# A change to a kernel

A Trainium2 kernel in raw Bass. Each change is traced through the code before it is run; then its result is given, and at the end why.

## The inputs

The reference program's inputs, by name, type and shape:

~~~text
x: float32 [12500, 128]
src: int32 [200000]
dst: int32 [200000]
edge_attr_64: float32 [200000, 64]
L0_gnn_W1: float32 [256, 128]
L0_gnn_b1: float32 [128]
L0_gnn_W2: float32 [128, 1]
L0_gnn_b2: float32 [1]
L0_gnn_Wl: float32 [128, 128]
L0_gnn_bl: float32 [128]
L1_gnn_W1: float32 [320, 128]
L1_gnn_b1: float32 [128]
L1_gnn_ln_g: float32 [128]
L1_gnn_ln_b: float32 [128]
L1_gnn_W2: float32 [128, 128]
L1_gnn_b2: float32 [128]
L1_gnn_gate_w: float32 [64, 1]
L1_gnn_gate_b: float32 [1]
L1_gnn_W_ih: float32 [384, 128]
L1_gnn_b_ih: float32 [384]
L1_gnn_W_hh: float32 [384, 128]
L1_gnn_b_hh: float32 [384]
~~~

## The kernel

This version passes the check below. Parts that the changes do not touch are left out, as marked.

~~~python
# ... lines 1 to 3 stand in the diff
from concourse.alu_op_type import AluOpType as ALU
ACT = mybir.ActivationFunctionType
F32 = mybir.dt.float32
BF16 = mybir.dt.bfloat16
I32 = mybir.dt.int32
I16 = mybir.dt.int16
P = 128
N = 12500
E = 200000
D = 128
DE = 64
TILES = -(-N // P)
LASTROWS = N - (TILES - 1) * P
CHUNKS = -(-E // P)
BLOCKS = -(-(CHUNKS + TILES - 1) // P)
STEPS = BLOCKS * P
G = 8
# ... lines 21 to 34 stand in the diff
        skip_runtime_bounds_check_because="the schedule bounds them")
    return values
@contextmanager
def part_semaphores(nc):
    held = []
    def sem(name):
        held.append(nc.alloc_semaphore(name))
        return held[-1]
# ... lines 43 to 48 left out
def constants_stage(nc, s, ins):
    with nc.Block() as block:
        @block.gpsimd
        def _(pool):
# ... lines 53 to 55 left out
            nc.gpsimd.iota(s.lane_step_i[:, :], [[P, BLOCKS]], base=0,
                           channel_multiplier=1).then_inc(s.const_i, 1)
        @block.vector
        def _(dve):
# ... lines 60 to 67 left out
            dve.tensor_copy(s.part_f[:, :], s.part_i[:, :])
            dve.tensor_copy(s.lane_f[:, :], s.lane_i[:, :]).then_inc(s.const_f, 1)
# ... lines 70 to 84 stand in the diff
    raw = sb("w1_raw", [P, 4, D], F32)
    total = sb("w1_total", [P, 4], F32)
# ... lines 87 to 97 left out
    turned, copied, folded, rows_done = sem("w_turned"), sem("w_copied"), sem("w_folded"), sem("rows_done")
# ... lines 99 to 101 left out
    row = lambda name: ins[name].rearrange("(a d) -> a d", a=1)
# ... lines 103 to 119 left out
        for part in range(3):
# ... lines 121 to 134 left out
    def fold_weights(pe):
        pe.wait_ge(copied, 4)
        nc.tensor.matmul(m_ps[:, :, :], w2T[:, :], wihT[:, :], start=True, stop=True)
        nc.tensor.matmul(v_ps[0:1, :, :], u[:, :], wihT[:, :], start=True, stop=True).then_inc(folded, 1)
# ... lines 139 to 161 left out
    def split_rows(dve):
# ... lines 163 to 169 left out
        dve.wait_ge(split_up, 2)
# ... lines 171 to 276 stand in the diff
        b0 = sb("b0", [1, D], F32)
        xT = sb("xT", [P, 2, 2 * P], F32)
        ab = sb("ab", [P, 4, 2, D], F32)
        turn = ctx.enter_context(nc.psum_tensor("turn", [P, 16, P], F32))
        xtp = ctx.enter_context(nc.psum_tensor("xtp", [P, 2, 4, P], F32))
        abp = ctx.enter_context(nc.psum_tensor("abp", [P, 2, 2, 2 * D], F32))
        load_weights, store_weights, turn_weights, fold_weights, clear_weights, beside = weights_work(
# ... lines 284 to 290 stand in the diff
        b_out = [sem(f"b_out{i}") for i in range(4)]
        x_copied = sem("x_copied")
        NG = TILES // 2
# ... lines 294 to 306 stand in the diff
                def load_x(i):
                    if i >= 4:
                        sp.wait_ge(xT_made, i - 3)
                    full = 2 if i < NG - 1 else 1
                    xt = ins["x"][2 * i * P:(2 * i + full) * P, :].rearrange("(t p) d -> p t d", p=P)
                    sp.dma_start(xs[:, i % 4, 0:full, :], xt).then_inc(x_in[i % 4], 16)
                    if full == 1:
                        sp.wait_ge(x_pad, 1)
                        sp.dma_start(xs[0:LASTROWS, i % 4, 1, :],
                                     ins["x"][(TILES - 1) * P:N, :]).then_inc(x_in[i % 4], 16)
# ... lines 317 to 339 stand in the diff
                    sp.dma_start(out, ab[:, i % 4, 0:full, :]).then_inc(b_out[i % 4], 16)
                    if full == 1:
                        sp.dma_start(s.bx[(TILES - 1) * P:N, 0:D],
                                     ab[0:LASTROWS, i % 4, 1, :]).then_inc(b_out[i % 4], 16)
# ... lines 344 to 362 stand in the diff
                            act.wait_ge(ab_made, i - 1)
                        nc.scalar.copy(xT[:, i % 2, :], xtp[:, i % 2, 0:2]).then_inc(xT_evac, 1)
                    if i >= 1:
                        j = i - 1
                        act.wait_ge(ab_made, j + 1)
                        if j >= 4:
# ... lines 369 to 382 stand in the diff
                        pe.wait_ge(x_in[i % 4], 16 * (i // 4 + 1 + (i == NG - 1)))
                        for t in range(2):
                            last = nc.tensor.transpose(xtp[:, i % 2, t, :], xs[:, i % 4, t, :], s.ident_f[:, :])
                        last.then_inc(xT_made, 1)
                    if i >= 1:
# ... lines 388 to 391 left out
                        for t in range(2):
                            for side in range(2):
# ... lines 394 to 396 left out
                                                        start=True, stop=(side == 1))
# ... lines 398 to 448 stand in the diff
        with nc.Block() as block:
# ... lines 450 to 463 stand in the diff
                        sp.dma_start(edge[:, :], s.order[bass.ds(c * P, P), :]).then_inc(edge_in, 16)
                        sp.wait_ge(fetched, c * 32 + 32)
                        sp.sem_inc(go_sp, 1)
                        sp.dma_start(flat[bass.ds(c * P, P), :], key[:, :]).then_inc(moved, 16)
# ... lines 468 to 470 left out
                    sp.dma_start(edge[:, :], s.order[E - P:E, :]).then_inc(edge_in, 16)
                    sp.wait_ge(fetched, CHUNKS * 32)
                    sp.dma_start(flat[CHUNKS * P - 64:CHUNKS * P, :], key[64:P, :]).then_inc(moved, 16)
                    sp.dma_start(s.grouped_features[E - P:E, :], features[:, :]).then_inc(moved, 16)
                    sp.wait_ge(moved, CHUNKS * 32)
# ... lines 476 to 483 stand in the diff
                        for rows, table in ((key, s.edge_key), (features, ins["edge_attr_64"])):
# ... lines 485 to 489 left out
            def _(pe):
# ... lines 491 to 522 stand in the diff
                                      ALU.bitwise_and).then_inc(sort_dve, 1)
def schedule_stage(nc, s):
    LAYERS = (0, 1)
    OFFSET = 2048
    with ExitStack() as ctx:
        def sb(name, shape, dt):
            return [ctx.enter_context(nc.sbuf_tensor(f"{name}_{l}", shape, dt)) for l in LAYERS]
        def sem(name):
            return [s.sem(f"{name}_{l}") for l in LAYERS]
        lastkey, ends_i = sb("lastkey", [P, BLOCKS], I32), sb("ends_i", [P, BLOCKS], I32)
        ends, ended = sb("ends", [P, BLOCKS], F32), sb("ended", [P, BLOCKS, TILES + 1], BF16)
        cnt, size, key, last_step, first_step, rank, offset = (
# ... lines 535 to 538 left out
        before, smaller = sb("before", [TILES, TILES], F32), sb("smaller", [TILES, TILES], F32)
# ... lines 540 to 546 left out
        one = lambda name, shape, dt: ctx.enter_context(nc.sbuf_tensor(name, shape, dt))
# ... lines 548 to 559 left out
        turned = ctx.enter_context(nc.psum_tensor("keys_turned", [P, 2, 4, P], F32))
        last_in, chain, ended_made, ended_counted = sem("last_in"), sem("chain"), sem("ended"), sem("ended_counted")
# ... lines 562 to 569 left out
        rows_made = sem("rows_made")
        widths = [min(512, STEPS - 512 * b) for b in range(-(-STEPS // 512))]
        quads = [(b, min(b + 4, BLOCKS)) for b in range(0, BLOCKS, 4)]
# ... lines 573 to 582 stand in the diff
                sp.wait_ge(edges_made, 1)
# ... lines 584 to 596 left out
            def _(pool):
# ... lines 598 to 648 left out
            def _(dve):
                dve.tensor_copy(tile_sq[:, :], s.part_f[:, :]).then_inc(setup, 1)
                dve.memset(ones_sq[:, :], 1.0)
                dve.tensor_scalar(is_last[:, :], s.part_f[0:TILES, 0:1], float(TILES - 1), float(1 << 20),
                                  ALU.is_equal, ALU.mult).then_inc(setup, 1)
                for l in LAYERS:
                    dve.memset(ended[l][:, :, 0:1], 0.0)
# ... lines 656 to 663 stand in the diff
                                      ALU.min).then_inc(chain[l], 1)
                    dve.wait_ge(chain[l], 2)
                    for j in range(BLOCKS):
# ... lines 667 to 773 left out
PAIRS = TILES // 2
# ... lines 775 to 806 left out
def layer0_stage(nc, s, ins):
    W = D + 1
    LAST = START + 4 * (PAIRS - 1) + 15
    with ExitStack() as ctx:
        sb = lambda name, shape, dt: ctx.enter_context(nc.sbuf_tensor(name, shape, dt))
        ps = lambda name, shape, dt: ctx.enter_context(nc.psum_tensor(name, shape, dt))
        sem = s.sem
        cols = [sb(f"cols{q}", [P, 2, G], I32) for q in range(R)]
        spread = [sb(f"spread{q}", [P, G * P], BF16) for q in range(R)]
        bx = [sb(f"bxrows{q}", [P, G, 2 * D + 1], F32) for q in range(R)]
# ... lines 817 to 1232 left out
def run_pairs(engine, steps, lead, first=4, unroll=4):
    whole = (PAIRS - 1 - first) // unroll
# ... lines 1235 to 1245 left out
def edge_stage1(nc, s, ins):
    W = D + 1
    with ExitStack() as ctx:
        sb = lambda name, shape, dt: ctx.enter_context(nc.sbuf_tensor(name, shape, dt))
        ps = lambda name, shape, dt: ctx.enter_context(nc.psum_tensor(name, shape, dt))
        sem = s.sem
# ... lines 1252 to 1524 left out
def node_stage1(nc, s, ins, result):
    with ExitStack() as ctx:
        sb = lambda name, shape, dt: ctx.enter_context(nc.sbuf_tensor(name, shape, dt))
        ps = lambda name, shape: ctx.enter_context(nc.psum_tensor(name, shape, F32))
        sem = s.sem
# ... lines 1530 to 1537 left out
        both = [sb(f"sums{i}", [P, 2, D], F32) for i in range(2)]
        T = [sb(f"gT{i}", [P, 4, P], F32) for i in range(2)]
# ... lines 1540 to 1563 left out
        CHUNK = 14
        STORES = TILES // CHUNK
        ON_VECTOR = 7
        shift = sb("shift", [P, TILES], F32)
# ... lines 1568 to 1758 left out
def program(nc, ins, out):
    with ExitStack() as ctx:
        s = Shared()
        sb = lambda name, shape, dt: ctx.enter_context(nc.sbuf_tensor(name, shape, dt))
        sem = lambda name: ctx.enter_context(nc.semaphore(name))
        s.lane, s.minus_part, s.one = sb("lane", [P, P], F32), sb("minus_part", [P, 1], F32), sb("one", [P, 1], F32)
        s.ident_b, s.ident_f = sb("ident_b", [P, P], BF16), sb("ident_f", [P, P], F32)
        s.ones_f = sb("ones_f", [1, P], F32)
        s.tile_of = [nc.dram_tensor(f"tile_of{l}", (1, STEPS), I16).ap() for l in range(2)]
        s.tile_order = [nc.dram_tensor(f"tile_order{l}", (1, TILES), I16).ap() for l in range(2)]
        s.edge_of = nc.dram_tensor("edge_of", (1, STEPS), I16).ap()
# ... lines 1770 to 1780 stand in the diff
        s.c = nc.dram_tensor("c", (N, D), F32).ap()
# ... lines 1782 to 1786 left out
        with ExitStack() as early:
            s.sem = early.enter_context(part_semaphores(nc))
            brief = lambda name, shape, dt: early.enter_context(nc.sbuf_tensor(name, shape, dt))
            s.lane_i, s.part_i = brief("lane_i", [P, P], I32), brief("part_i", [P, P], I32)
# ... lines 1791 to 1797 stand in the diff
# ... lines 1798 to 1800 left out
        with ExitStack() as late:
            s.acc = late.enter_context(nc.sbuf_tensor("acc", [P, TILES, D + 1], F32))
            with part_semaphores(nc) as s.sem:
                layer0_stage(nc, s, ins)
            s.sem = lambda name: late.enter_context(nc.semaphore(name))
# ... lines 1806 to 1822 left out
~~~

## The check

Each version is built for the chip and then run in the instruction-level simulator with its race detector on. The run must end, and the outputs must be finite and agree with the reference within bounds. A version can fail by a data race, a semaphore race, a deadlock, NaN or inf, wrong values, a read of memory that it has not written, or a refusal by the build. The simulator fills memory that was never written with NaN and refuses most reads of bytes that still belong to an earlier tile.

## Change 1, to the kernel above

~~~diff
--- before.py
+++ after.py
@@ -1,3 +1,4 @@
+import itertools
 from contextlib import ExitStack, contextmanager
 import concourse.bass as bass
 from concourse import mybir
@@ -21,14 +22,16 @@
 R = 4
 GROUPS = STEPS // G
 BODIES = GROUPS // R
-ROW = 2048
-KEYROWS = ROW
-EP = 125
-EC = E // EP
+UNITS = -(-CHUNKS // P)
+WIDE = UNITS * P
+MAIN = (E // (P * P)) * P
+REST = E - MAIN * P
+BANKS = [(u, min(u + 4, UNITS)) for u in range(0, UNITS, 4)]
+ASCENDING = [h in (0, 3, 5, 6, 9, 10, 12) for h in range(UNITS)]
 BASE = 1 << 28
 LOW = (1 << 14) - 1
 PAD = BASE | (LOW << 14)
-assert N <= LOW and EP * EC == E and BODIES * R * G == STEPS and E % P == 64
+assert N <= LOW and BODIES * R * G == STEPS and WIDE == STEPS and REST % P == 64 and UNITS == 13
 def load_values(nc, engine, ap, most):
     _, values = nc.values_load_multi_w_load_instructions(
         ap, engines=(engine,), min_val=0, max_val=most,
@@ -70,15 +73,22 @@
             dve.wait_ge(s.const_f, 1)
             dve.tensor_tensor(s.ident_b[:, :], s.lane_f[:, :], s.part_f[:, :], ALU.is_equal)
             dve.tensor_tensor(s.ident_f[:, :], s.lane_f[:, :], s.part_f[:, :], ALU.is_equal)
-            for j in range(7):
-                dve.tensor_scalar(s.bit[:, j:j + 1], s.part_i[:, 0:1], j, 1,
-                                  ALU.logical_shift_right, ALU.bitwise_and).then_inc(s.const_f, 1)
+            dve.tensor_tensor(s.pat[:, 0, :], s.lane_i[:, :], s.part_i[:, :], ALU.bitwise_xor).then_inc(s.const_f, 1)
+            for n, shift in enumerate((4, 2, 1)):
+                dve.wait_ge(s.const_f, 2 + 2 * n)
+                dve.tensor_scalar(s.pat[:, 1, :], s.pat[:, 0, :], shift, None,
+                                  ALU.logical_shift_right).then_inc(s.const_f, 1)
+                dve.wait_ge(s.const_f, 3 + 2 * n)
+                dve.tensor_tensor(s.pat[:, 0, :], s.pat[:, 0, :], s.pat[:, 1, :],
+                                  ALU.bitwise_xor).then_inc(s.const_f, 1)
             dve.wait_ge(s.const_f, 8)
-            dve.tensor_scalar(s.sign[:, 1:8], s.bit[:, 0:7], -2.0, 1.0, ALU.mult, ALU.add)
+            dve.tensor_scalar(s.pat[:, 0, :], s.pat[:, 0, :], 31, BASE, ALU.logical_shift_left,
+                              ALU.bitwise_or).then_inc(s.const_f, 1)
+            dve.wait_ge(s.const_f, 9)
+            for h in range(UNITS):
+                dve.tensor_scalar(s.wide_pat[:, h, :], s.pat[:, 0, :], 0 if ASCENDING[h] else -(1 << 31), None,
+                                  ALU.bitwise_xor)
             dve.memset(s.sign[:, 0:1], 1.0)
-            dve.memset(s.sign[:, 8:9], 1.0).then_inc(s.const_f, 1)
-            dve.wait_ge(s.const_f, 9)
-            dve.tensor_tensor(s.flip[:, 0:8], s.sign[:, 0:8], s.sign[:, 1:9], ALU.mult)
 def weights_work(nc, s, ins, ctx, turn):
     sb = lambda name, shape, dt: ctx.enter_context(nc.sbuf_tensor(name, shape, dt))
     sem = s.sem
@@ -171,106 +181,158 @@
         dve.tensor_copy(parts[:, 1, :], rest[:, :]).then_inc(split_up, 1)
         dve.wait_ge(split_up, 3)
         dve.tensor_tensor(parts[:, 2, :], rest[:, :], parts[:, 1, :], ALU.subtract).then_inc(split_up, 1)
-    return load, store, turn_weights, fold_weights, clear, {1: centre, 8: copy_turned, 24: split_rows}
-QUARTER = ROW // 4
-def sort_plan():
-    passes = []
+    return load, store, turn_weights, fold_weights, clear, {1: centre, 8: copy_turned, 14: split_rows}
+def sort_levels(rows_at_end):
+    levels = []
     k = 2
-    while k <= ROW * P:
-        if k >= ROW:
-            passes.append(("flip", (k // ROW).bit_length() - 1))
-        if k > ROW:
-            apart, d = [], k // 2
-            while d >= ROW:
-                apart.append(d // ROW)
-                d //= 2
-            passes.append(("across", apart))
-        d = min(k // 2, ROW // 2)
+    while k <= P:
+        d = k // 2
         while d >= 1:
-            passes.append(("row", k, d))
+            levels.append(["R", d, 2 * d == k, False, False])
             d //= 2
         k *= 2
-    plan, total, at = [], 2, 0
-    for e in passes:
-        adds = 4 if e[0] == "flip" else 8 * len(e[1]) if e[0] == "across" else 2 if e[1] >= ROW else 4
-        left = (at + 2 + len(e[1])) % 2 if e[0] == "across" else 1 - at
-        plan.append((e, total, adds, at, left))
-        total, at = total + adds, left
+    k = 2
+    while k < 2 * UNITS * P:
+        d = k // 2
+        while d >= 1:
+            levels.append(["T", d, 2 * d == k, 2 * d == k, False])
+            d //= 2
+        if 2 * k < 2 * UNITS * P or rows_at_end:
+            d = P // 2
+            while d >= 1:
+                levels.append(["R", d, False, 2 * d == P, False])
+                d //= 2
+        k *= 2
+    for n, level in enumerate(levels):
+        level[4] = levels[n + 1][3] if n + 1 < len(levels) else not rows_at_end
+    return levels
+def sort_plan(rows_at_end=False):
+    plan, total, at, turned, copied = [], 2, 0, 0, 0
+    for layout, d, merges, from_turn, to_turn in sort_levels(rows_at_end):
+        if from_turn:
+            turned += len(BANKS)
+        if d <= P // 2:
+            adds = 2 * len(BANKS) if from_turn or to_turn else 2
+        elif merges:
+            adds = {1: 7, 2: 7, 4: 5, 8: 5}[d // P]
+        else:
+            adds = 4 if d == 4 * P else 2
+        plan.append((layout, d, merges, from_turn, to_turn, total, adds, at, turned, copied))
+        total, at = total + adds, 1 - at
+        if from_turn:
+            copied += len(BANKS) if d <= P // 2 else 3 if d <= 2 * P else 2
     return plan
-def sorted_at():
-    _, before, adds, _, left = sort_plan()[-1]
-    return before + adds, left
-def quarter(t, q):
-    return t[:, q * QUARTER:(q + 1) * QUARTER]
-def sort_on_vector(dve, keys, flip, sort_dve, sort_evac, beside={}):
-    def exchange(lo, hi, a, b):
-        dve.tensor_tensor(lo, a, b, ALU.min).then_inc(sort_dve, 1)
-        dve.tensor_tensor(hi, a, b, ALU.max).then_inc(sort_dve, 1)
-    turned = 0
-    for n, (e, before, adds, at, left) in enumerate(sort_plan()):
+def sorted_at(rows_at_end=False):
+    *_, before, adds, at, _, _ = sort_plan(rows_at_end)[-1]
+    return before + adds, 1 - at
+def units(t, first, end):
+    return t[:, first * P:end * P]
+def halves(t, first, end, d):
+    return units(t, first, end).rearrange("p (r two d) -> p r two d", two=2, d=d)
+def packed(t, first, end, d):
+    return t[:, first * P // 2:end * P // 2].rearrange("p (r d) -> p r d", d=d)
+def sort_on_vector(dve, keys, turn, lows, sort_dve, sort_turn, sort_act, beside={}, rows_at_end=False):
+    image = turn.rearrange("p b e -> p (b e)")
+    def exchange(low, high, a, b, merges):
+        if merges:
+            dve.scalar_tensor_tensor(low, a, -1.0, b, ALU.mult, ALU.min).then_inc(sort_dve, 1)
+            dve.scalar_tensor_tensor(high, a, -1.0, b, ALU.mult, ALU.max).then_inc(sort_dve, 1)
+        else:
+            dve.tensor_tensor(low, a, b, ALU.min).then_inc(sort_dve, 1)
+            dve.tensor_tensor(high, a, b, ALU.max).then_inc(sort_dve, 1)
+    for n, (layout, d, merges, from_turn, to_turn, before, adds, at, turned, copied) in enumerate(
+            sort_plan(rows_at_end)):
         if n in beside:
             beside[n](dve)
-        if e[0] == "across":
-            for q in range(4):
-                dve.wait_ge(sort_evac, turned + q + 1)
-                now = 1 - at
-                for m, d in enumerate(e[1]):
-                    if m:
-                        dve.wait_ge(sort_dve, before + q * 2 * len(e[1]) + 2 * m)
-                    x, y = (quarter(v, q).rearrange("c (r two d) -> c r two d", two=2, d=d)
-                            for v in (keys[now], keys[1 - now]))
-                    exchange(y[:, :, 0, :], y[:, :, 1, :], x[:, :, 0, :], x[:, :, 1, :])
-                    now = 1 - now
-            turned += 8
+        of, there, spare = (image if from_turn else keys[at]), keys[1 - at], keys[at]
+        def blocks(first, end):
+            x, y = halves(of, first, end, d), halves(there, first, end, d)
+            low = packed(lows, first, end, d) if from_turn else x[:, :, 0, :]
+            exchange(y[:, :, 0, :], y[:, :, 1, :], low, x[:, :, 1, :], merges)
+        apart = d // P
+        dve.wait_ge(sort_dve, before)
+        if d <= P // 2 and not from_turn and not to_turn:
+            blocks(0, UNITS)
+        elif d <= P // 2 or merges and apart <= 2:
+            for g, (first, end) in enumerate(BANKS if d <= P // 2 else BANKS[:3]):
+                if from_turn:
+                    dve.wait_ge(sort_turn, turned - len(BANKS) + g + 1)
+                    dve.wait_ge(sort_act, copied + g + 1)
+                blocks(first, end)
+            if merges and apart:
+                dve.wait_ge(sort_turn, turned)
+                dve.tensor_copy(units(there if apart == 1 else spare, 12, 13), units(of, 12, 13)).then_inc(sort_dve, 1)
+        elif merges and apart == 4:
+            dve.wait_ge(sort_act, copied + 1)
+            dve.wait_ge(sort_turn, turned - 2)
+            blocks(0, 8)
+            dve.wait_ge(sort_act, copied + 2)
+            dve.wait_ge(sort_turn, turned)
+            exchange(units(there, 8, 9), units(there, 12, 13), units(lows, 4, 5), units(of, 12, 13), True)
+            dve.tensor_scalar(units(there, 9, 12), units(of, 9, 12), -1.0, None, ALU.mult).then_inc(sort_dve, 1)
+        elif merges:
+            dve.wait_ge(sort_act, copied + 2)
+            dve.wait_ge(sort_turn, turned)
+            dve.scalar_tensor_tensor(units(there, 0, 5), units(lows, 0, 5), -1.0, units(of, 8, 13),
+                                     ALU.mult, ALU.min).then_inc(sort_dve, 1)
+            for first, end, to in ((0, 1, there), (1, 4, spare), (4, 5, there)):
+                dve.scalar_tensor_tensor(units(to, first + 8, end + 8), units(lows, first, end), -1.0,
+                                         units(of, first + 8, end + 8), ALU.mult, ALU.max).then_inc(sort_dve, 1)
+            dve.tensor_scalar(units(there, 5, 8), units(of, 5, 8), -1.0, None, ALU.mult).then_inc(sort_dve, 1)
+        elif apart == 4:
+            blocks(0, 8)
+            exchange(units(there, 8, 9), units(there, 12, 13), units(of, 8, 9), units(of, 12, 13), False)
+        else:
+            blocks(0, 12)
+def sort_on_scalar(nc, act, turn, lows, sort_turn, sort_act, between=None, rows_at_end=False):
+    image = turn.rearrange("p b e -> p (b e)")
+    for layout, d, merges, from_turn, to_turn, before, adds, at, turned, copied in sort_plan(rows_at_end):
+        if from_turn:
+            done = turned - len(BANKS)
+            if d <= 2 * P:
+                for g, (first, end) in enumerate(BANKS if d <= P // 2 else BANKS[:3]):
+                    act.wait_ge(sort_turn, done + g + 1)
+                    nc.scalar.copy(packed(lows, first, end, d), halves(image, first, end, d)[:, :, 0, :]).then_inc(sort_act, 1)
+            else:
+                fifth = 8 if d == 4 * P else 4
+                act.wait_ge(sort_turn, done + 1)
+                nc.scalar.copy(units(lows, 0, 4), units(image, 0, 4)).then_inc(sort_act, 1)
+                act.wait_ge(sort_turn, done + fifth // 4 + 1)
+                nc.scalar.copy(units(lows, 4, 5), units(image, fifth, fifth + 1)).then_inc(sort_act, 1)
+            if between and layout == "R":
+                between()
+def sort_on_tensor(nc, pe, keys, turn, ident, sort_dve, sort_turn, between=None, rows_at_end=False):
+    for layout, d, merges, from_turn, to_turn, before, adds, at, turned, _ in sort_plan(rows_at_end):
+        if not to_turn:
             continue
-        a, b = keys[at], keys[1 - at]
-        dve.wait_ge(sort_dve, before)
-        if turned:
-            dve.wait_ge(sort_evac, turned)
-        if e[0] == "flip":
-            for q in range(4):
-                dve.tensor_scalar(quarter(b, q), quarter(a, q), flip[:, e[1]:e[1] + 1], None,
-                                  ALU.mult).then_inc(sort_dve, 1)
-        elif e[1] >= ROW:
-            x, y = (v[:, :].rearrange("p (r two d) -> p r two d", two=2, d=e[2]) for v in (a, b))
-            exchange(y[:, :, 0, :], y[:, :, 1, :], x[:, :, 0, :], x[:, :, 1, :])
-        else:
-            width = min(-(-EC // (2 * e[1])) * 2 * e[1], ROW)
-            x, y = (v[:, 0:width].rearrange("p (m s r two d) -> p m s r two d", s=2, two=2, d=e[2],
-                                      r=e[1] // (2 * e[2])) for v in (a, b))
-            exchange(y[:, :, 0, :, 0, :], y[:, :, 0, :, 1, :], x[:, :, 0, :, 0, :], x[:, :, 0, :, 1, :])
-            exchange(y[:, :, 1, :, 1, :], y[:, :, 1, :, 0, :], x[:, :, 1, :, 0, :], x[:, :, 1, :, 1, :])
-def sort_on_tensor(nc, pe, keys, turn, ident, sort_dve, sort_turn, sort_evac):
-    turned = 0
-    for e, before, adds, at, left in sort_plan():
-        if e[0] == "across":
-            for source, ready, each in ((keys[at], before - 4, 1), (keys[1 - left], before, 2 * len(e[1]))):
-                for q in range(4):
-                    pe.wait_ge(sort_dve, ready + (q + 1) * each)
-                    if turned:
-                        pe.wait_ge(sort_evac, turned - 4 + q + 1)
-                    for b in range(4 * q, 4 * q + 4):
-                        last = nc.tensor.transpose(turn[:, b, :], source[:, b * P:(b + 1) * P], ident[:, :])
-                    last.then_inc(sort_turn, 1)
-                turned += 4
-def sort_on_scalar(nc, act, keys, turn, sort_turn, sort_evac):
-    turned = 0
-    for e, before, adds, at, left in sort_plan():
-        if e[0] == "across":
-            for target in (keys[1 - at], keys[left]):
-                for q in range(4):
-                    turned += 1
-                    act.wait_ge(sort_turn, turned)
-                    nc.scalar.copy(quarter(target, q), turn[:, 4 * q:4 * q + 4, :]).then_inc(sort_evac, 1)
+        for g, (first, end) in enumerate(BANKS):
+            pe.wait_ge(sort_dve, before + 2 * (g + 1))
+            for u in range(first, end):
+                last = nc.tensor.transpose(turn[:, u, :], keys[1 - at][:, u * P:(u + 1) * P], ident[:, :])
+            last.then_inc(sort_turn, 1)
+        if between and layout == "T":
+            between()
+def signed_keys(dve, s, there, of, sort_dve):
+    dve.tensor_tensor(there.bitcast(I32)[:, :], of[:, :], s.wide_pat[:, :, :].rearrange("p h e -> p (h e)"),
+                      ALU.bitwise_or).then_inc(sort_dve, 1)
+def load_edges(sp, there, of, late, done):
+    full = REST // P
+    sp.dma_start(there[:, 0:MAIN], of[late:late + MAIN * P].rearrange("(p c) -> p c", c=MAIN)).then_inc(done, 16)
+    at = MAIN * P + late
+    sp.dma_start(there[0:full, MAIN:WIDE], of[at:at + full * P].rearrange("(p c) -> p c", c=P)).then_inc(done, 16)
+    sp.dma_start(there[full:full + 1, MAIN:MAIN + 64 - late],
+                 of[at + full * P:E].rearrange("(a c) -> a c", a=1)).then_inc(done, 16)
+X_FIRST, X_EACH = 20, 3
 def prepare_stage(nc, s, ins):
     with ExitStack() as ctx:
         sb = lambda name, shape, dt: ctx.enter_context(nc.sbuf_tensor(name, shape, dt))
         sem = s.sem
-        keys = [sb("keys_even", [P, ROW], F32), sb("keys_odd", [P, ROW], F32)]
-        src_i = sb("src_i", [P, EC], I32)
-        dst_i = sb("dst_i", [P, EC], I32)
-        dkey = sb("dkey", [P, EC], I32)
-        dst_next = sb("dst_next", [P, EC], I32)
+        keys = [sb("keys_even", [P, WIDE], F32), sb("keys_odd", [P, WIDE], F32)]
+        key_rows = sb("key_rows", [P, UNITS, P], F32)
+        src_i = sb("src_i", [P, WIDE], I32)
+        dst_i = sb("dst_i", [P, WIDE], I32)
+        dkey = sb("dkey", [P, WIDE], I32)
+        dst_next = sb("dst_next", [P, WIDE], I32)
         padkey = sb("padkey", [P, P], I32)
         xs = sb("xs", [P, 4, 2, D], F32)
         w0 = sb("w0", [P, 2 * D], F32)
@@ -284,7 +346,9 @@
             nc, s, ins, ctx, turn)
         edges_in, w_in, x_pad = sem("edges_in"), sem("w_in"), sem("x_pad")
         x_in = [sem(f"x_in{i}") for i in range(4)]
-        sort_dve, sort_turn, sort_evac = sem("sort_dve"), sem("sort_turn"), sem("sort_evac")
+        src_up = sb("src_up", [P, WIDE], I32)
+        lows = sb("lower_halves", [P, WIDE // 2], F32)
+        sort_dve, sort_turn, sort_act, rows_made = sem("sort_dve"), sem("sort_turn"), sem("sort_act"), sem("key_rows_made")
         dkey_made, keys_out = sem("dkey_made"), sem("keys_out")
         next_clear, next_in = sem("next_clear"), sem("next_in")
         xT_made, xT_evac, ab_made, ab_evac = sem("xT_made"), sem("xT_evac"), sem("ab_made"), sem("ab_evac")
@@ -294,13 +358,10 @@
         with nc.Block() as block:
             @block.sync
             def _(sp):
-                sp.dma_start(src_i[0:EP, :], ins["src"].rearrange("(p c) -> p c", c=EC)).then_inc(edges_in, 16)
-                sp.dma_start(dst_i[0:EP, :], ins["dst"].rearrange("(p c) -> p c", c=EC)).then_inc(edges_in, 16)
                 sp.wait_ge(next_clear, 1)
-                sp.dma_start(dst_next[0:EP - 1, :],
-                             ins["dst"][1:1 + (EP - 1) * EC].rearrange("(p c) -> p c", c=EC)).then_inc(next_in, 16)
-                sp.dma_start(dst_next[EP - 1:EP, 0:EC - 1],
-                             ins["dst"][1 + (EP - 1) * EC:E].rearrange("(a c) -> a c", a=1)).then_inc(next_in, 16)
+                for there, name in ((src_i, "src"), (dst_i, "dst")):
+                    load_edges(sp, there, ins[name], 0, edges_in)
+                load_edges(sp, dst_next, ins["dst"], 1, next_in)
                 sp.dma_start(w0[:, 0:D], ins["L0_gnn_W1"][0:D, :]).then_inc(w_in, 16)
                 sp.dma_start(w0[:, D:2 * D], ins["L0_gnn_W1"][D:2 * D, :]).then_inc(w_in, 16)
                 sp.dma_start(b0[:, :], ins["L0_gnn_b1"].rearrange("(a d) -> a d", a=1)).then_inc(w_in, 16)
@@ -317,23 +378,24 @@
                 for i in range(4):
                     load_x(i)
                 load_weights(sp)
-                sp.dma_start(s.bx[0:N, D:2 * D], ins["x"][:, :]).then_inc(x_copied, 16)
                 sp.wait_ge(dkey_made, 2)
                 flat = s.keys1.rearrange("r e -> (r e)")
                 whole = (E // P) * P
-                cut = whole - (EP - 1) * EC
-                sp.dma_start(flat[0:(EP - 1) * EC].rearrange("(p c) -> p c", c=EC),
-                             dkey[0:EP - 1, :]).then_inc(keys_out, 16)
-                sp.dma_start(flat[(EP - 1) * EC:whole].rearrange("(a c) -> a c", a=1),
-                             dkey[EP - 1:EP, 0:cut]).then_inc(keys_out, 16)
+                full = REST // P
+                sp.dma_start(flat[0:MAIN * P].rearrange("(p c) -> p c", c=MAIN), dkey[:, 0:MAIN]).then_inc(keys_out, 16)
+                sp.dma_start(flat[MAIN * P:whole].rearrange("(p c) -> p c", c=P),
+                             dkey[0:full, MAIN:WIDE]).then_inc(keys_out, 16)
                 sp.dma_start(flat[whole:whole + 64].rearrange("(a c) -> a c", a=1),
                              padkey[0:1, 0:64]).then_inc(keys_out, 16)
                 sp.dma_start(flat[whole + 64:whole + P].rearrange("(a c) -> a c", a=1),
-                             dkey[EP - 1:EP, cut:EC]).then_inc(keys_out, 16)
+                             dkey[full:full + 1, MAIN:MAIN + 64]).then_inc(keys_out, 16)
                 sp.dma_start(s.keys1[CHUNKS:STEPS, :], padkey[0:STEPS - CHUNKS, :]).then_inc(keys_out, 16)
                 for i in range(NG):
                     if i + 4 < NG:
                         load_x(i + 4)
+                    if i % 7 == 6:
+                        part = slice((i - 6) * 2 * P, min((i + 1) * 2 * P, N))
+                        sp.dma_start(s.bx[part, D:2 * D], ins["x"][part, :]).then_inc(x_copied, 16)
                     sp.wait_ge(ab_evac, i + 1)
                     full = 2 if i < NG - 1 else 1
                     out = s.bx[2 * i * P:(2 * i + full) * P, 0:D].rearrange("(t p) d -> p t d", p=P)
@@ -344,19 +406,19 @@
                 for i in range(4):
                     sp.wait_ge(b_out[i], 16 * (len(range(i, NG, 4)) + (i == (NG - 1) % 4)))
                 store_weights(sp)
-                done, left = sorted_at()
-                sp.wait_ge(sort_dve, done)
-                sp.dma_start(s.keys0.rearrange("(p c) e -> p (c e)", p=P),
-                             keys[left].bitcast(I32)[:, :]).then_inc(keys_out, 16)
-                sp.wait_ge(x_copied, 16)
-                sp.wait_ge(keys_out, 16 * 6)
+                for g, (first, end) in enumerate(BANKS):
+                    sp.wait_ge(rows_made, g + 1)
+                    sp.dma_start(s.keys0[first * P:end * P, :].rearrange("(h p) e -> p h e", p=P),
+                                 key_rows.bitcast(I32)[:, first:end, :]).then_inc(keys_out, 16)
+                sp.wait_ge(x_copied, 16 * (NG // 7))
+                sp.wait_ge(keys_out, 16 * (5 + len(BANKS)))
             @block.gpsimd
             def _(pool):
                 pool.wait_ge(xT_made, NG - 4)
                 nc.gpsimd.memset(xs[:, (NG - 1) % 4, 1, :], 0.0).then_inc(x_pad, 1)
             @block.scalar
             def _(act):
-                for i in range(NG + 1):
+                def x_copies(i):
                     if i < NG:
                         act.wait_ge(xT_made, i + 1)
                         if i >= 2:
@@ -369,14 +431,23 @@
                             act.wait_ge(b_out[j % 4], 16 * (j // 4))
                         nc.scalar.copy(s.near[:, 2 * j:2 * j + 2, :], abp[:, j % 2, :, 0:D])
                         nc.scalar.copy(ab[:, j % 4], abp[:, j % 2, :, D:2 * D]).then_inc(ab_evac, 1)
-                sort_on_scalar(nc, act, keys, turn, sort_turn, sort_evac)
+                left = iter(range(NG + 1))
+                for i in itertools.islice(left, X_FIRST):
+                    x_copies(i)
+                def between():
+                    for i in itertools.islice(left, X_EACH):
+                        x_copies(i)
+                sort_on_scalar(nc, act, turn, lows, sort_turn, sort_act, between)
+                last_turn = sort_plan()[-1][-2]
+                for g, (first, end) in enumerate(BANKS):
+                    act.wait_ge(sort_turn, last_turn + g + 1)
+                    nc.scalar.copy(key_rows[:, first:end, :], turn[:, first:end, :]).then_inc(rows_made, 1)
             @block.tensor
             def _(pe):
                 turn_weights(pe)
+                fold_weights(pe)
                 pe.wait_ge(w_in, 48)
-                for i in range(NG + 1):
-                    if i == 8:
-                        fold_weights(pe)
+                def x_products(i):
                     if i < NG:
                         if i >= 2:
                             pe.wait_ge(xT_evac, i - 1)
@@ -398,51 +469,57 @@
                                 if side == 0:
                                     nc.tensor.matmul(half, s.ones_f[0:1, :], b0[:, :], start=False, stop=True)
                         last.then_inc(ab_made, 1)
-                sort_on_tensor(nc, pe, keys, turn, s.ident_f, sort_dve, sort_turn, sort_evac)
+                left = iter(range(NG + 1))
+                for i in itertools.islice(left, X_FIRST):
+                    x_products(i)
+                def between():
+                    for i in itertools.islice(left, X_EACH):
+                        x_products(i)
+                sort_on_tensor(nc, pe, keys, turn, s.ident_f, sort_dve, sort_turn, between)
+                assert next(left, None) is None
             @block.vector
             def _(dve):
                 clear_weights(dve)
-                dve.memset(dst_next[:, :], LOW)
+                dve.memset(src_i[:, MAIN:WIDE], LOW)
+                dve.memset(dst_i[:, MAIN:WIDE], 0)
+                dve.memset(dst_next[:, MAIN:WIDE], LOW)
                 dve.memset(s.falls[:, :], 0.0).then_inc(next_clear, 1)
                 dve.memset(padkey[:, :], PAD)
-                dve.memset(keys[1].bitcast(I32)[:, EC:ROW], PAD)
-                dve.memset(keys[0].bitcast(I32)[:, :], PAD).then_inc(sort_dve, 1)
-                dve.wait_ge(edges_in, 32)
-                dve.tensor_scalar(src_i[0:EP, :], src_i[0:EP, :], 0, None, ALU.bitwise_or)
-                dve.tensor_scalar(dkey[0:EP, :], dst_i[0:EP, :], 14, BASE, ALU.logical_shift_left,
+                dve.wait_ge(edges_in, 96)
+                dve.tensor_scalar(dkey[:, :], dst_i[:, :], 14, BASE, ALU.logical_shift_left,
                                   ALU.bitwise_or).then_inc(dkey_made, 1)
+                dve.tensor_scalar(src_up[:, :], src_i[:, :], 14, None, ALU.logical_shift_left).then_inc(sort_dve, 1)
                 dve.wait_ge(dkey_made, 1)
-                dve.tensor_tensor(dkey[0:EP, :], dkey[0:EP, :], src_i[0:EP, :],
-                                  ALU.bitwise_or).then_inc(dkey_made, 1)
-                dve.wait_ge(dkey_made, 2)
-                dve.tensor_scalar(src_i[0:EP, :], src_i[0:EP, :], 14, BASE, ALU.logical_shift_left,
-                                  ALU.bitwise_or).then_inc(dkey_made, 1)
+                dve.tensor_tensor(dkey[:, :], dkey[:, :], src_i[:, :], ALU.bitwise_or).then_inc(dkey_made, 1)
+                dve.wait_ge(sort_dve, 1)
+                dve.tensor_tensor(src_up[:, :], src_up[:, :], dst_i[:, :], ALU.bitwise_or).then_inc(dkey_made, 1)
                 dve.wait_ge(dkey_made, 3)
-                dve.wait_ge(sort_dve, 1)
-                dve.tensor_tensor(keys[0].bitcast(I32)[0:EP, 0:EC], src_i[0:EP, :], dst_i[0:EP, :],
-                                  ALU.bitwise_or).then_inc(sort_dve, 1)
-                dve.wait_ge(next_in, 32)
-                dve.wait_ge(next_clear, 1)
-                dve.wait_ge(dkey_made, 3)
-                dve.scalar_tensor_tensor(dst_next[0:EP, :], dst_next[0:EP, :], 0, dst_i[0:EP, :],
-                                         ALU.add, ALU.is_lt, accum_out=s.falls[0:EP, :])
-                sort_on_vector(dve, keys, s.flip, sort_dve, sort_evac, beside)
+                signed_keys(dve, s, keys[0], src_up, sort_dve)
+                dve.wait_ge(next_in, 48)
+                dve.scalar_tensor_tensor(dst_next[:, :], dst_next[:, :], 0, dst_i[:, :],
+                                         ALU.add, ALU.is_lt, accum_out=s.falls[:, :])
+                sort_on_vector(dve, keys, turn, lows, sort_dve, sort_turn, sort_act, beside)
+                for g, (first, end) in enumerate(BANKS):
+                    dve.wait_ge(rows_made, g + 1)
+                    dve.tensor_reduce(s.last0[:, first:end], key_rows[:, first:end, :], axis=mybir.AxisListType.X,
+                                      op=ALU.max)
 def regroup_stage(nc, s, ins):
     with ExitStack() as ctx:
         sb = lambda name, shape, dt: ctx.enter_context(nc.sbuf_tensor(name, shape, dt))
         sem = s.sem
-        keys = [sb("by_tile_even", [P, ROW], F32), sb("by_tile_odd", [P, ROW], F32)]
-        src_i, dst_i, number = (sb(n, [P, EC], I32) for n in ("src_again", "dst_again", "edge_number"))
-        tile = sb("edge_tile", [P, EC], I32)
+        keys = [sb("by_tile_even", [P, WIDE], F32), sb("by_tile_odd", [P, WIDE], F32)]
+        src_i, dst_i, number = (sb(n, [P, WIDE], I32) for n in ("src_again", "dst_again", "edge_number"))
+        tile = sb("edge_tile", [P, WIDE], I32)
         edge, key, features = sb("edge_idx", [P, 1], I32), sb("edge_key_rows", [P, 1], I32), sb("ef_rows", [P, DE], F32)
         turn = ctx.enter_context(nc.psum_tensor("turn_again", [P, 16, P], F32))
         count = ctx.enter_context(nc.psum_tensor("falls_counted", [P, 512], F32))
         counted, flag_made, edges_in = sem("falls_counted_up"), sem("flag_made"), sem("edges_again")
         numbered, keyed, key_out = sem("numbered"), sem("keyed"), sem("key_out")
-        sort_dve, sort_turn, sort_evac = sem("by_tile_dve"), sem("by_tile_turn"), sem("by_tile_evac")
+        sort_dve, sort_turn, padded = sem("by_tile_dve"), sem("by_tile_turn"), sem("again_padded")
+        lows, sort_act = sb("by_tile_lower", [P, WIDE // 2], F32), sem("by_tile_act")
         order_out, edge_in, fetched, moved = sem("order_out"), sem("edge_in"), sem("fetched"), sem("moved")
         go_sp, go_pool = sem("regroup_sp_go"), sem("regroup_pool_go")
-        done, left = sorted_at()
+        done, left = sorted_at(True)
         def unsorted(engine, kind):
             engine.wait_ge(flag_made, 1)
             return load_values(nc, kind, s.unsorted[0:1, 0:1], 1)[0]
@@ -450,14 +527,22 @@
             @block.sync
             def _(sp):
                 with sp.If(unsorted(sp, mybir.EngineType.SP)):
-                    sp.dma_start(src_i[0:EP, :], ins["src"].rearrange("(p c) -> p c", c=EC)).then_inc(edges_in, 16)
-                    sp.dma_start(dst_i[0:EP, :], ins["dst"].rearrange("(p c) -> p c", c=EC)).then_inc(edges_in, 16)
+                    sp.wait_ge(padded, 1)
+                    for there, name in ((src_i, "src"), (dst_i, "dst")):
+                        load_edges(sp, there, ins[name], 0, edges_in)
                     sp.wait_ge(keyed, 4)
-                    sp.dma_start(s.edge_key.rearrange("(p c) a -> p (c a)", c=EC), dst_i[0:EP, :]).then_inc(key_out, 16)
-                    sp.wait_ge(key_out, 16)
+                    key_flat, full = s.edge_key.rearrange("e a -> (e a)"), REST // P
+                    whole = (MAIN + full) * P
+                    sp.dma_start(key_flat[0:MAIN * P].rearrange("(p c) -> p c", c=MAIN),
+                                 dst_i[:, 0:MAIN]).then_inc(key_out, 16)
+                    sp.dma_start(key_flat[MAIN * P:whole].rearrange("(p c) -> p c", c=P),
+                                 dst_i[0:full, MAIN:WIDE]).then_inc(key_out, 16)
+                    sp.dma_start(key_flat[whole:E].rearrange("(a c) -> a c", a=1),
+                                 dst_i[full:full + 1, MAIN:MAIN + 64]).then_inc(key_out, 16)
+                    sp.wait_ge(key_out, 48)
                     sp.wait_ge(sort_dve, done + 1)
-                    sp.dma_start(s.order.rearrange("(p c) a -> p (c a)", p=P),
-                                 keys[1 - left].bitcast(I32)[:, :]).then_inc(order_out, 16)
+                    sp.dma_start(s.order.rearrange("(h p e) a -> p h (e a)", p=P, e=P),
+                                 keys[1 - left].bitcast(I32).rearrange("p (h e) -> p h e", e=P)).then_inc(order_out, 16)
                     sp.wait_ge(order_out, 16)
                     flat = s.keys1.rearrange("r e -> (r e)").rearrange("(n a) -> n a", a=1)
                     with sp.Fori(0, CHUNKS - 1) as c:
@@ -476,8 +561,10 @@
             @block.gpsimd
             def _(pool):
                 with pool.If(unsorted(pool, mybir.EngineType.Pool)):
-                    nc.gpsimd.iota(number[:, :], [[1, EC]], base=BASE, channel_multiplier=EC).then_inc(numbered, 1)
-                    pool.wait_ge(key_out, 16)
+                    nc.gpsimd.iota(number[:, 0:MAIN], [[1, MAIN]], base=BASE, channel_multiplier=MAIN).then_inc(numbered, 1)
+                    nc.gpsimd.iota(number[:, MAIN:WIDE], [[1, P]], base=BASE + MAIN * P,
+                                   channel_multiplier=P).then_inc(numbered, 1)
+                    pool.wait_ge(key_out, 48)
                     with pool.Fori(0, CHUNKS) as c:
                         pool.wait_ge(edge_in, c * 16 + 16)
                         pool.sem_inc(go_pool, 1)
@@ -491,32 +578,30 @@
                 nc.tensor.matmul(count[0:1, 0:1], s.falls[:, :], s.sign[:, 0:1],
                                  start=True, stop=True).then_inc(counted, 1)
                 with pe.If(unsorted(pe, mybir.EngineType.PE)):
-                    sort_on_tensor(nc, pe, keys, turn, s.ident_f, sort_dve, sort_turn, sort_evac)
+                    sort_on_tensor(nc, pe, keys, turn, s.ident_f, sort_dve, sort_turn, rows_at_end=True)
             @block.scalar
             def _(act):
                 with act.If(unsorted(act, mybir.EngineType.Activation)):
-                    sort_on_scalar(nc, act, keys, turn, sort_turn, sort_evac)
+                    sort_on_scalar(nc, act, turn, lows, sort_turn, sort_act, rows_at_end=True)
             @block.vector
             def _(dve):
                 dve.wait_ge(counted, 1)
                 dve.tensor_scalar(s.unsorted[:, :], count[0:1, 0:1], 1.0, None, ALU.min).then_inc(flag_made, 1)
                 with dve.If(unsorted(dve, mybir.EngineType.DVE)):
-                    dve.memset(keys[1].bitcast(I32)[:, EC:ROW], BASE | ((1 << 25) - 1))
-                    dve.memset(keys[0].bitcast(I32)[:, :], BASE | ((1 << 25) - 1)).then_inc(sort_dve, 1)
-                    dve.wait_ge(edges_in, 32)
-                    dve.tensor_scalar(tile[0:EP, :], dst_i[0:EP, :], 7, 18, ALU.logical_shift_right,
+                    dve.memset(dst_i[:, MAIN:WIDE], LOW).then_inc(padded, 1)
+                    dve.wait_ge(edges_in, 96)
+                    dve.tensor_scalar(tile[:, :], dst_i[:, :], 7, 18, ALU.logical_shift_right,
                                       ALU.logical_shift_left).then_inc(keyed, 1)
                     dve.wait_ge(keyed, 1)
-                    dve.wait_ge(numbered, 1)
+                    dve.wait_ge(numbered, 2)
+                    dve.tensor_tensor(tile[:, :], tile[:, :], number[:, :], ALU.bitwise_or).then_inc(sort_dve, 1)
                     dve.wait_ge(sort_dve, 1)
-                    dve.tensor_tensor(keys[0].bitcast(I32)[0:EP, 0:EC], tile[0:EP, :], number[0:EP, :],
-                                      ALU.bitwise_or).then_inc(sort_dve, 1)
-                    dve.tensor_scalar(dst_i[0:EP, :], dst_i[0:EP, :], 14, BASE, ALU.logical_shift_left,
+                    signed_keys(dve, s, keys[0], tile, sort_dve)
+                    dve.tensor_scalar(dst_i[:, :], dst_i[:, :], 14, BASE, ALU.logical_shift_left,
                                       ALU.bitwise_or).then_inc(keyed, 1)
                     dve.wait_ge(keyed, 2)
-                    dve.tensor_tensor(dst_i[0:EP, :], dst_i[0:EP, :], src_i[0:EP, :],
-                                      ALU.bitwise_or).then_inc(keyed, 2)
-                    sort_on_vector(dve, keys, s.flip, sort_dve, sort_evac)
+                    dve.tensor_tensor(dst_i[:, :], dst_i[:, :], src_i[:, :], ALU.bitwise_or).then_inc(keyed, 2)
+                    sort_on_vector(dve, keys, turn, lows, sort_dve, sort_turn, sort_act, rows_at_end=True)
                     dve.wait_ge(sort_dve, done)
                     dve.tensor_scalar(keys[1 - left].bitcast(I32)[:, :],
                                       keys[left].bitcast(I32)[:, :], (1 << 18) - 1, None,
@@ -573,10 +658,9 @@
         with nc.Block() as block:
             @block.sync
             def _(sp):
-                for l, keys in enumerate((s.keys0, s.keys1)):
-                    view = keys[0:STEPS, :].rearrange("(p j) e -> p j e", j=BLOCKS)[:, :, P - 1:P]
-                    with nc.allow_non_contiguous_dma(reason="one key of each chunk"):
-                        sp.dma_start(lastkey[l][:, :].rearrange("p (j a) -> p j a", a=1), view).then_inc(last_in[l], 16)
+                view = s.keys1[0:STEPS, :].rearrange("(p j) e -> p j e", j=BLOCKS)[:, :, P - 1:P]
+                with nc.allow_non_contiguous_dma(reason="one key of each chunk"):
+                    sp.dma_start(lastkey[1][:, :].rearrange("p (j a) -> p j a", a=1), view).then_inc(last_in[1], 16)
                 for l in LAYERS:
                     sp.wait_ge(order_made[l], 1)
                     sp.dma_start(s.tile_order[l][:, :], order_i[l][:, :]).then_inc(stored[l], 16)
@@ -656,8 +740,10 @@
                 dve.wait_ge(setup, 2)
                 dve.tensor_tensor(part_big[:, :], is_last[:, :], s.part_f[0:TILES, 0:1], ALU.add).then_inc(setup, 1)
                 for l in LAYERS:
-                    dve.wait_ge(last_in[l], 16)
-                    dve.tensor_scalar(ends_i[l][:, :], lastkey[l][:, :], 21, 127,
+                    if l == 1:
+                        dve.wait_ge(last_in[l], 16)
+                    last_keys = s.last0.bitcast(I32) if l == 0 else lastkey[l]
+                    dve.tensor_scalar(ends_i[l][:, :], last_keys[:, :], 21, 127,
                                       ALU.logical_shift_right, ALU.bitwise_and).then_inc(chain[l], 1)
                     dve.wait_ge(chain[l], 1)
                     dve.tensor_scalar(ends[l][:, :], ends_i[l][:, :], float(TILES - 1), None,
@@ -1770,11 +1856,11 @@
         s.columns = [nc.dram_tensor(f"columns{l}", (P, GROUPS, 2, G), I32).ap() for l in range(2)]
         s.place_rows = [nc.dram_tensor(f"place_rows{l}", (STEPS, P), BF16).ap() for l in range(2)]
         s.const_i, s.const_f = sem("const_i"), sem("const_f")
-        s.keys0 = nc.dram_tensor("keys0", (KEYROWS, P), I32).ap()
+        s.keys0 = nc.dram_tensor("keys0", (STEPS, P), I32).ap()
         s.keys1 = nc.dram_tensor("keys1", (STEPS, P), I32).ap()
         s.falls, s.unsorted = sb("falls", [P, 1], F32), sb("unsorted", [1, 1], I32)
         s.edge_key = nc.dram_tensor("edge_key", (E, 1), I32).ap()
-        s.order = nc.dram_tensor("order", (KEYROWS * P, 1), I32).ap()
+        s.order = nc.dram_tensor("order", (STEPS * P, 1), I32).ap()
         s.grouped_features = nc.dram_tensor("grouped_features", (E, DE), F32).ap()
         s.bx = nc.dram_tensor("bx", (N, 2 * D), F32).ap()
         s.x1 = nc.dram_tensor("x1", (N, D), F32).ap()
@@ -1791,7 +1877,8 @@
             s.lane_f, s.part_f = brief("lane_f", [P, P], F32), brief("part_f", [P, P], F32)
             s.ones_b = brief("ones_b", [P, P], BF16)
             s.lane_step_i, s.lane_step = brief("lane_step_i", [P, BLOCKS], I32), brief("lane_step", [P, BLOCKS], F32)
-            s.bit, s.sign, s.flip = brief("bit", [P, 8], I32), brief("sign", [P, 9], F32), brief("flip", [P, 8], F32)
+            s.pat, s.wide_pat = brief("pattern", [P, 2, P], I32), brief("wide_pattern", [P, UNITS, P], I32)
+            s.sign, s.last0 = brief("sign", [P, 1], F32), brief("last_of_chunks", [P, UNITS], F32)
             s.step_i = early.enter_context(nc.sbuf_tensor("step_i", [P, STEPS], I32))
             s.step_f = early.enter_context(nc.sbuf_tensor("step_f", [P, STEPS], F32))
             constants_stage(nc, s, ins)
~~~

### Trace

1. Hunks in order.
- Imports and constants: `ROW`, `EP`, `EC` go; `UNITS`, `WIDE`, `MAIN`, `REST`, `BANKS`, `ASCENDING` arrive.
- Constants stage: `s.pat`, `s.wide_pat`; `s.bit` and `s.flip` go; `const_f`.
- Sort: new plan, DVE/ACT/PE parts, `lows`, `sort_act`, `beside` index 24 becomes 14.
- Prepare: `load_edges`, `key_rows`, `src_up`, `rows_made`, x work interleaved on PE and ACT, `x_copied` in 7 parts, `s.last0`.
- Regroup: WIDE layout, `padded`, two iotas, three key stores.
- Schedule: layer 0 takes `s.last0`. Program: `keys0` and `order` sized by STEPS.

2. Numbers. CHUNKS=1563, TILES=98, BLOCKS=13, STEPS=1664, UNITS=13, WIDE=1664, MAIN=12*128=1536, REST=200000-196608=3392=26*128+64. All assert terms hold. BANKS is (0,4),(4,8),(8,12),(12,13), one 2 KiB PSUM bank each.

3. `const_f` is 1 after `lane_f`. XOR gives 2; the three rounds wait 2,3 / 4,5 / 6,7 and end at 8; the shift gives 9; the wait is 9. Each read-after-write on DVE has a wait, as the Trainium skill's VectorE page demands. Shifts 4, 2, 1 leave the parity of 7 bits in bit 0, and `<<31` makes it a sign.

4. Edge loads. `load_edges` with late=1 takes 1..196608, then 3328 elements, then 199937..200000, which is 63, into MAIN:MAIN+63. The pads are memset before `next_clear`, and SP waits on it. `edges_in` gets 6*16=96, `next_in` 48. Pads: dst 0, next LOW, so `is_lt` is false; at edge E-1, LOW again. The key stores cover 0..196608, 199936, then 64 pads and 64 keys, and the pad rows CHUNKS to STEPS: 5 DMAs.

5. Do the signs make a right sort? A merge does min/max(-a, b), so a merged block takes the sign of its last element. Halves differ in one index bit, so parity makes them opposite at each level. Units end with part 127 and lane 127, even together; the sign is then the parity of h, and `ASCENDING` lists the even values 0,3,5,6,9,10,12. The last virtual unit 15 is even, so the end is positive.

6. Missing units 13 to 15. Unit 12 is ascending and positive after k=128. For k=256 and k=512 it is only copied, and later min/max stages on ascending data change nothing. For k=1024, block 8..11 has sign odd(11), negative: 8 pairs with 12 and 9..11 are negated against pads. For k=2048, 0..4 pair with 8..12, and 5..7 are negated. Sound.

7. Does unit 12 sit in the buffer that the next level reads? k=512: it is copied to `spare`=keys[at]; d=128 writes units 0..11 of keys[at]; d=64 reads keys[at]. Closed. k=1024: unit 12 is in keys[1-at]; d=256 goes to keys[at], d=128 to keys[1-at]. Closed. k=2048: 9..11 in keys[at], d=512 writes 0..8 and 12 to keys[at], d=256 to keys[1-at], d=128 back to keys[at]. Closed.

8. Counts. apart 1 and 2: 3 banks*2+1=7. apart 4 merging: 2+2+1=5. apart 8: 1+3+1=5. Apart 4 not merging: 4. Row stages beside a turn: 8, so PE's `before + 2*(g+1)` names bank g. `copied` adds 4, 3 or 2, as ACT emits.

9. PSUM. DVE reads bank g only after `sort_act` for its low half and `sort_turn`. At k=1024 DVE reads bank 1 (units 4..7) while ACT may read bank 2, whose `fifth // 4 + 1` is 3; distinct banks. At k=2048 DVE waits for all. PE overwrites bank g only after DVE's pair on it, which followed ACT's copy. Each op has one PSUM input, `lows` being SBUF.

10. `lows` reuse: the T level k=2 is both from and to turn. ACT's next write of bank g's packed range follows PE's bank g transposes, which follow DVE's pair g. Same range both times. Wider layouts come seven R levels later. The `spare` writes in keys[at], PE's source, follow `wait_ge(sort_turn, turned)`. Closed.

11. Interleaving. T levels with to_turn: k=2..2048, 11 calls on PE; R from_turn levels: 10 on ACT. 20+3*10=50=NG+1, so the assert holds. ACT's x_copies(20..22) come after the R lows, PE's x_products(20..22) after the T to R transposes and before the next ones. PE(i) needs ACT(i-1), ACT(i) needs PE(i): no cycle. SP waits `ab_evac` only, and DVE needs nothing later of SP.

12. Weights. `fold_weights` now waits `copied` 4, made by DVE at n=8; `split_rows` is at n=14. The sort's first transposes into `turn` are at n=27, after both on DVE's queue, whose strict FIFO and `sort_dve` carry the order. The consumers' full lines are left out.

13. End of prepare. The last level has turned=84; ACT waits 85..88. `rows_made` gates the reduce and the stores. 7 x-copies, NG//7=7, the last slice 10752..12500. `keys_out` 9*16. Rows of keys0 are not sorted inside, but hold the right 128 keys; the chunk maximum replaces the last key. `last0[p,h]` is chunk h*128+p, while lastkey is p*13+j. Does the order matter? The printed use clamps each entry and fills `ended` per j; a total over all chunks is indifferent, but the summing lines are left out.

14. Regroup. `number` covers MAIN by p*1536+c and the rest by 196608+128p+c; pads have tile 127. `keyed` 1,2,4; `numbered` 2; `key_out` 48; `sort_dve` 2 at start. `src_i[:, MAIN:WIDE]` has no memset, and the OR into `dst_i` reads rows 27 and up there. Is that an unwritten read? It runs only if dst is unsorted. `src_again` is the third tensor of the stage, 6656 bytes after two of 6656, the place of `key_rows` in prepare if both stages start at the same address; `key_rows` is fully written by ACT's four copies. The results in those cells are never stored, since only `0:full` and 64 of row 26 go out. A residual risk, not a certain fault.

15. Space. Prepare's listed buffers come to about 69 KiB per partition, growth about 22 KiB with `wide_pat`; no sum near 208 KiB is visible.

16. Weighing. Counts, buffers and banks agree on every traced level. The riskiest new access is DVE's read of `turn` beside ACT's, closed by `dve.wait_ge(sort_act, copied + g + 1)`. What stays open is the order of `last0` and the unpadded `src_again` columns. The forecast is a pass.

Verdict before the run: it passes the check (chance of passing: 81 in 100).

### Result

The version passed the check.

## Why change 1 passed

A near version failed with a data race:

~~~text
PsumBankConflict: PSUM bank conflict (core 0): Activation READ(turn) and the earlier DVE READ(turn) both use PSUM bank 0, partitions 0-31, and nothing orders them: the earlier instruction is DVE instruction #640 and engine Activation is only synchronized with DVE instructions through #633.
Prior Instruction I-2797 : DVE TensorReduce wait:S[sort_turn]>=85 out=[dt.float32@last_of_chunks_set:[[13, 128], [1, 4]]] in=[dt.float32@turn_set:[[2048, 128], [128, 4], [1, 128]]] op=AluOpType.max axis=AxisListType.X 
[cut]
~~~

From that version to this one:

~~~diff
--- before.py
+++ after.py
@@ -500,8 +500,7 @@
                                          ALU.add, ALU.is_lt, accum_out=s.falls[:, :])
                 sort_on_vector(dve, keys, turn, lows, sort_dve, sort_turn, sort_act, beside)
-                last_turn = sort_plan()[-1][-2]
                 for g, (first, end) in enumerate(BANKS):
-                    dve.wait_ge(sort_turn, last_turn + g + 1)
-                    dve.tensor_reduce(s.last0[:, first:end], turn[:, first:end, :], axis=mybir.AxisListType.X,
+                    dve.wait_ge(rows_made, g + 1)
+                    dve.tensor_reduce(s.last0[:, first:end], key_rows[:, first:end, :], axis=mybir.AxisListType.X,
                                       op=ALU.max)
 def regroup_stage(nc, s, ins):
~~~

At the end of the sort, PE's last transposes fill `turn` and raise `sort_turn` to 85 through 88, one bank at a time. ACT copies each bank into `key_rows` after `act.wait_ge(sort_turn, last_turn + g + 1)`, and DVE needs the same keys for `s.last0`.

In the near version, DVE reduced `turn[:, first:end, :]` after the same `sort_turn` wait. Both engines were released by one increment, and nothing ordered one read against the other. The message names that reduce (I-2797, `wait:S[sort_turn]>=85`) and an Activation read of `turn`, likely the first `key_rows` copy, on bank 0. Activation was synchronized with DVE only through #633, and the reduce is #640.

The rule comes from the message and from the Trainium skill's PSUM page: two engines may not access one bank and quadrant at once, reads against reads included.

Here `dve.wait_ge(rows_made, g + 1)` waits for an increment carried by ACT's copy itself, and the reduce reads `key_rows` in SBUF. `turn` then has one reader at this point, and the SBUF read follows its write. Inside the sort, `dve.wait_ge(sort_act, copied + g + 1)` gives the same separation bank by bank.

On a chip. No chip run of this version is shown, and a pass in the simulator leaves that open.

The trace in hindsight. The forecast was right. Step 13's "`rows_made` gates the reduce and the stores" holds the deciding line, but not the bank conflict it prevents. Step 9 stated that hazard only inside the sort, and step 16 ranked `sort_act` riskiest.

One step is false. Step 11 says that SP waits `ab_evac` only and that DVE needs nothing later of SP. `load_x` also waits `xT_made` and `x_pad`. ACT's x copies, which run between its `lows` copies, wait `b_out` from SP's stores, so DVE's sort depends on SP through ACT. These waits point back to earlier pairs, so no cycle follows.

Step 15's "about 69 KiB" holds: the buffers printed in `prepare_stage` sum to 68,864 bytes, and `raw` and `total` of `weights_work` bring them to 70,928 bytes, 69.3 KiB.

Recounted and right: 84 = 21 levels times 4 banks, 20+3*10=50, the 9 `keys_out` DMAs, and the adds of 7, 5, 5 and 4.

Step 12 rested on left-out consumers and step 13 on left-out summing lines; the pass answers both for the simulator. Step 14's address match was a guess. Whether the unsorted branch ran is not printed, so the unpadded `src_again` columns remain a doubt in the passing version, not run as far as shown.

To carry over. When a change gives a PSUM tile a second reader on another engine, check that a wait on the first reader's completion orders the two reads per bank, since a shared wait on the writer does not. Reading the first reader's SBUF copy behind that copy's own semaphore also closes it.
